# A change to a kernel

A Trainium2 kernel in raw Bass. Each change is traced through the code before it is run; then its result is given, and at the end why.

## The inputs

The reference program's inputs, by name, type and shape:

~~~text
L0_attn_x: float32 [2, 1024, 256]
L0_attn_slope_rate: float32 [16, 1, 1]
L0_attn_W_qkvu: float32 [1024, 256]
L0_attn_W_out: float32 [256, 256]
L0_ffn_wg: float32 [8, 256]
L0_ffn_sh_gate: float32 [512, 256]
L0_ffn_sh_up: float32 [512, 256]
L0_ffn_sh_down: float32 [256, 512]
L0_ffn_ex_gate: float32 [8, 512, 256]
L0_ffn_ex_up: float32 [8, 512, 256]
L0_ffn_ex_down: float32 [8, 256, 512]
L0_c: float32 [2, 256]
L0_wmod: float32 [256, 1536]
~~~

## The kernel

This version passes the check below. Parts that the changes do not touch are left out, as marked.

~~~python
import numpy as np
from contextlib import ExitStack
import concourse.bass as bass
from concourse import mybir
P = 128
B, S, D = 2, 1024, 256
KD = D // P
NH, DH = 16, 16
HP = P // DH
NT = B * S // P
NC = S // P
NE, FF, NSH = 8, 512, 8
KF = FF // P
TOP = 2
PIECE = KD * FF
NPIECE = 3
SLOT = 2 * NPIECE * PIECE
SHARED_AT = NE * SLOT + 4 * NH * P
NG = TOP * NT + NE - 1
ROW = 2 * D + 4
ACC = B * S + P
LN_EPS, RMS_EPS = 1e-5, 1e-6
GT = 4
XPOOL = 3
RT_PICKED, RT_DONE = 17, 35
def build(nc, t):
    f32, bf16, i32, u32 = mybir.dt.float32, mybir.dt.bfloat16, mybir.dt.int32, mybir.dt.uint32
    ALU, ACT, AX = mybir.AluOpType, mybir.ActivationFunctionType, mybir.AxisListType
    ctx = ExitStack()
    with ctx:
        def sb(name, shape, dt=f32):
            return ctx.enter_context(nc.sbuf_tensor(name, shape, dt))
        def sem(name):
            return ctx.enter_context(nc.semaphore(name))
# ... lines 35 to 37 left out
        def in_att(n):
            at[0] += n
            return att[:, at[0] - n:at[0]]
# ... lines 41 to 45 left out
        wqkvu = in_att(KD * 4 * D).rearrange("p (k n) -> p k n", k=KD)
        sp = in_att(NH * P).bitcast(bf16).rearrange("p (a j h n) -> p a j h n", a=2, j=4, h=4)
        utok = in_att(2 * D).rearrange("p (a n) -> p a n", a=2)
        vp = in_att(2 * D).bitcast(bf16).rearrange("p (a b n) -> p a b n", a=2, b=2)
        xres = sb("xres", [P, NT, D])
        h2s = sb("h2s", [P, NT, ROW], bf16)
        w_parts = sb("w_hl", [P, KD * 4 * D])
        w_hl = w_parts[:].bitcast(bf16).rearrange("p (a k n) -> p a k n", a=2, k=KD)
# ... lines 54 to 56 left out
        def keep(name):
            return kept[:, kept_at[name]:kept_at[name] + KEPT_PARTS[name]]
# ... lines 59 to 76 left out
        mv2 = sb("mv2", [P, 2, 2])
        rs2 = sb("rs2", [P, 2, 6])
# ... lines 79 to 83 left out
        def carve(n, dt=f32):
            words = n if dt == f32 else n // 2
            used[0] += words
            return tmp[:, used[0] - words:used[0]] if dt == f32 else tmp[:, used[0] - words:used[0]].bitcast(dt)
        def two(n=D):
            return carve(2 * n).rearrange("p (a n) -> p a n", a=2)
        def two_t():
            return carve(2 * D).rearrange("p (a k n) -> p a k n", a=2, k=KD)
# ... lines 92 to 95 left out
        ytok, sq, yT, xn2, h2, h2T = two(), two(), two_t(), two(), two(), two_t()
# ... lines 97 to 99 left out
        sg = [carve(FF) for _ in range(2)]
# ... lines 101 to 106 left out
        sd = score[:, NH * P:2 * NH * P].rearrange("p (j h n) -> p j h n", j=4, h=4)
        def stage(x, q):
            if isinstance(x, int):
                at_ = (x + 1) * SLOT + 2 * q * PIECE
                return wx[:, at_:at_ + 2 * PIECE].bitcast(f32)
            return wx[:].bitcast(f32)[:, bass.ds((x + 1) * (SLOT // 2) + q * PIECE, PIECE)]
# ... lines 113 to 115 left out
        def route(n, dt=f32):
            rused[0] += n
            a = rt[:, rused[0] - n:rused[0]]
            return a if dt == f32 else a.bitcast(dt)
        def route3(dt=f32):
            return route(NT * NE, dt).rearrange("p (t e) -> p t e", t=NT)
        lm, ex, pr, eq, pick, m1, m2, pr2, pos = (route3() for _ in range(9))
# ... lines 123 to 136 left out
        onesb = sb("onesb", [P, P], bf16)
        jt = sb("jt", [1, NG])
        cbc = h2s[:].rearrange("p t d -> p (t d)").bitcast(f32)[:, KD * 6 * D:KD * (6 * D + B * P)].rearrange(
            "p (k b n) -> p k b n", k=KD, b=B)
        wout = h2s[:].rearrange("p t d -> p (t d)").bitcast(f32)[:, KD * (6 * D + B * P):KD * (7 * D + B * P)].rearrange(
            "p (k n) -> p k n", k=KD)
        ps = ctx.enter_context(nc.psum_tensor("ps", [P, 8, 512], f32))
        tabs = h2T.rearrange("p a k n -> p (a k n)")
        lag, causal, posn = tabs[:, 0:P], tabs[:, P:2 * P], tabs[:, 2 * P:3 * P + 1]
        early = sd.rearrange("p j h n -> p (j h n)").rearrange("p (a b c n) -> p a b c n", a=2, b=B, c=2)
        sgn, mag = early[:, 0], early[:, 1]
        def half(bank, at, n=P):
            return ps[:, bank, at:at + n]
        names = ("w c0 c mod z0 z1 lz v0 a0 v1 a1 v2 p2 v3 mc mr vm va st mv sdv rs nm xn tp he "
                 "qkp kh qkr qe ue "
                 "wo wqh wql hl qf ql qs vp vr vb vl kp kd qd yt yte sh slo s sdm sg oe u umm kvv in_ sq y a r0 r x1 bs mv2 sd2 rc2 nm2 xn2 ha h h2 hi lo "
                 "tb hte lg le out cc ccb ge "
                 "cva cvd cvp fill ws wh wl rt rex rp sc1 sc2 mt2 "
                 "xt xe g u2 sl hh hi2 lo2 ht he2 yd ye acc gw gy meta0").split()
        s = {n: sem("s_" + n) for n in names}
        s_xg = [sem(f"s_xg{i}") for i in range(2)]
        s_x = [sem(f"s_xin{g}") for g in range(NT // GT)]
        s_st = [sem(f"s_st{i}") for i in range(2)]
        s_ld = [sem(f"s_ld{q}") for q in range(NPIECE)]
        s_qb = [sem(f"s_qb{i}") for i in range(2)]
        TURN_BANKS = (0, 1, 6, 7)
        PASSES = ((0, 0), (0, 1), (1, 0))
        block = ctx.enter_context(nc.Block())
        def late(c, b, k):
            c, b = c - (k + 1 - b) // 2, (b + k) % 2
            if isinstance(c, int) and not (0 <= c < NC):
                return None
            return 2 * c + b, c + NC * b, b
        def steps(eng, step, ahead=(), peel=NC):
            for c in range(3):
                for b in range(2):
# ... lines 173 to 177 left out
                for b in range(2):
                    step(c, b)
            for i, (c, b) in enumerate(((NC, 0), (NC, 1), (NC + 1, 0))):
                if ahead and ahead[i]:
                    ahead[i]()
                step(c, b)
        def wait(eng, name, value):
            if not isinstance(value, int) or value > 0:
                eng.wait_ge(s[name] if isinstance(name, str) else name, value)
        def loop(eng, count, body):
            body(0)
            with eng.Fori(1, count) as i:
                body(i)
        def cols(tile):
            return bass.ts(tile, P)
        NF = NT + NG
        LO, MID, HI = 6, NT - 2, NT + 6
        LAST = HI + (NF - HI - 2) // 2 * 2
        def attention_over(e):
            e.wait_ge(s["le"], NT)
            e.wait_ge(s["lo"], NT)
            e.wait_ge(s["kvv"], KD * NT)
        def pipeline(eng, step, between=None, begin=-1):
            for f in range(-1, LO):
                if f >= begin:
                    step(f, f % 2)
                if between:
                    between(f)
            with eng.Fori(LO, MID, 2) as f:
                for j in range(2):
                    step(f + j, j, False)
# ... lines 209 to 215 left out
        def tile_at(f, k, p, routed):
            if isinstance(f, int):
                g = f - k
                return (g, g % 2, g >= NT) if 0 <= g < NF else None
            return f - k, (p - k) % 2, routed
        def late_rows(f):
            return isinstance(f, int) and f == NT - 1
        def inner_free(e, g, routed):
            if routed and not (isinstance(g, int) and g < NT + 2):
                wait(e, "ht", g - NT - 1)
            else:
                wait(e, "yd", g - 1)
        def place(g, p):
            c = (g - p) // 2
            return c + NC * p
        def weights(part, low):
            return low * NPIECE * PIECE + part * PIECE
        @block.sync
        def _(e):
            xin = t["x"].rearrange("(t p) d -> p t d", p=P)
            for g in range(NT // GT):
                e.dma_start(xres[:, GT * g:GT * (g + 1), :], xin[:, GT * g:GT * (g + 1), :]).then_inc(s_x[g], 16)
            e.dma_start(wmod[:], t["wmod"]).then_inc(s["mod"], 16)
            e.dma_start(wqkvu, t["wqkvu"]).then_inc(s["w"], 16)
            e.dma_start(wout, t["wout"]).then_inc(s["wo"], 16)
            for q in range(NPIECE):
                e.dma_start(early_stage[:, q * PIECE:(q + 1) * PIECE], t["wexp"][NSH, :, q, :]).then_inc(s["ws"], 16)
            e.wait_ge(s["ws"], 16 * NPIECE)
            e.wait_ge(s["z0"], 2)
            zeros = qbd[0].rearrange("p k h a n -> p (k h a n)").bitcast(u32)
# ... lines 246 to 254 left out
            def step(c, b):
# ... lines 256 to 259 left out
                if isinstance(c, int) and n == 0:
                    e.wait_ge(s["ql"], 2 * KD * B)
                    e.wait_ge(s["z0"], 2)
                if isinstance(c, int) and n == 2:
                    e.wait_ge(s["ql"], 2 * KD * NT // GT)
                wait(e, "s", 4 * n - 4)
                for h in range(HP):
                    rows = slice(h * DH, (h + 1) * DH)
                    e.dma_start(qbd[b][rows, :, h].rearrange("p k a n -> p k (a n)"),
                                q_hl[rows, :, bass.ds(tile, 1)].rearrange("p k t a n -> p k (t a n)")).then_inc(s_qb[b], 16)
            steps(e, step)
            def load_expert(x):
                for q in range(NPIECE):
                    if x:
                        e.wait_ge(s_ld[q], 16 * x)
                    e.dma_start(stage(x, q), t["wexp"][x, :, q, :]).then_inc(s_ld[q], 16)
            def load_rows(g, p, routed):
                if routed:
# ... lines 278 to 282 left out
                    e.dma_start(xg[p].bitcast(u32).unsqueeze(1),
                                t["xg"].rearrange("(j p) d -> p j d", p=P)[:, bass.ds(row, 1), :]).then_inc(s_xg[p], 16)
                else:
                    if isinstance(g, int) and g < 2:
                        e.wait_ge(s["lo"], g + 1)
                        e.wait_ge(s["tp"], NT)
                    wait(e, "xe", g - 1)
                    e.dma_start(xg[p][:, 0:2 * D].unsqueeze(1), h2s[:, bass.ds(place(g, p), 1), 0:2 * D]).then_inc(s_xg[p], 16)
            def store_shared(g, p):
                wait(e, "ye", g + 1)
                e.dma_start(t["acc"][0:B * S, :].rearrange("(t p) d -> p t d", p=P)[:, bass.ds(place(g, p), 1), :],
                            yb[p].unsqueeze(1)).then_inc(s_st[p], 16)
            load_rows(0, 0, False)
            load_rows(1, 1, False)
            e.wait_ge(s["vp"], NT)
            e.wait_ge(s["qd"], NT)
            e.wait_ge(s["y"], NT)
            e.wait_ge(s["sg"], 4 * NT)
            load_expert(0)
            load_expert(1)
            e.wait_ge(s["lo"], NT)
            for x in range(NE):
                for g in range(2 * x + 2, 2 * x + 4):
# ... lines 306 to 330 left out
        def _(e):
# ... lines 332 to 334 left out
            for k in range(KD):
                e.wait_ge(s["wqh"], k + 1)
                e.tensor_tensor(w_hl[:, 1, k], wqkvu[:, k], w_hl[:, 0, k], ALU.subtract).then_inc(s["wql"], 1)
            for q in range(NPIECE):
                e.wait_ge(s["wh"], q + 1)
                at_ = SHARED_AT
                e.tensor_tensor(wx[:, at_ + weights(q, 1):at_ + weights(q, 1) + PIECE],
                                early_stage[:, q * PIECE:(q + 1) * PIECE],
                                wx[:, at_ + weights(q, 0):at_ + weights(q, 0) + PIECE], ALU.subtract).then_inc(s["wl"], 1)
            def prepare(n, tile, p):
                if isinstance(n, int) and n == 2:
                    e.wait_ge(s["ql"], 2 * KD * NT // GT)
                wait(e, "in_", n - 1)
                parts = q_hl[:, :, bass.ds(tile, 1)]
                e.tensor_tensor(qdec[:, p].unsqueeze(2), parts[:, :, :, 0], parts[:, :, :, 1], ALU.add).then_inc(s["qs"], 1)
                wait(e, "qs", n + 1)
                e.tensor_tensor(qdec[:, p], qdec[:, p], dq[:, :, :], ALU.mult).then_inc(s["qd"], 1)
            def step(c, b):
                nx, me, pp = (late(c, b, k) for k in (-1, 0, 3))
                if me is not None:
                    n, tile, p = me
                    wait(e, "vr", 3 * n + 2)
                    wait(e, "sg", 4 * n - 4)
                    e.tensor_tensor(vp[:, p, 1], vtok[:, p, :], vp[:, p, 0], ALU.subtract).then_inc(s["vl"], 1)
                if pp is not None:
                    w, tile, p = pp
                    wait(e, "xn2", w + 1)
                    e.tensor_tensor(xn2[:, p], xn2[:, p], modr[:, p, 2], ALU.mult).then_inc(s["ha"], 1)
                    wait(e, "ha", w + 1)
                    wait(e, "tb", w - 1)
                    wait(e, "hi", w - 1)
                    e.tensor_tensor(h2[:, p], xn2[:, p], modr[:, p, 1], ALU.add).then_inc(s["h2"], 1)
                if nx is not None:
                    prepare(*nx)
                if pp is not None:
                    wait(e, "hi", w + 1)
                    wait(e, "h2", w + 1)
                    e.tensor_tensor(h2s[:, bass.ds(tile, 1), D:2 * D], h2[:, p:p + 1, :],
                                    h2s[:, bass.ds(tile, 1), 0:D], ALU.subtract).then_inc(s["lo"], 1)
            e.wait_ge(s["ql"], 2 * KD * B)
            e.wait_ge(s["p2"], 1)
            prepare(0, 0, 0)
            steps(e, step, peel=NC - 1)
            attention_over(e)
            e.memset(dst_i[:], 0)
            def split_low(x):
                q = NPIECE - 1
                e.wait_ge(s["cva"], NPIECE * (x + 1))
                wait(e, "cvp", x)
                at_ = x * SLOT
                e.tensor_tensor(wx[:, at_ + weights(q, 1):at_ + weights(q, 1) + PIECE], stage(x, q),
                                wx[:, at_ + weights(q, 0):at_ + weights(q, 0) + PIECE], ALU.subtract).then_inc(s["cvp"], 1)
            def dispatch(which, tiles):
                for n in tiles:
                    e.indirect_dma_start(t["xg"], bass.IndirectOffsetOnAxis(ap=(idx1, idx2)[which][:, n:n + 1], axis=0),
                                         h2s[:, n, :].bitcast(u32), None).then_inc(s[("sc1", "sc2")[which]], 16)
# ... lines 391 to 400 left out
            for g in range(NG):
                e.wait_ge(s["meta0"], g + 1)
                e.wait_ge(s["ye"], NT + g + 1)
                if g:
                    e.wait_ge(s["acc"], 16 * g)
                e.indirect_dma_start(t["acc"], bass.IndirectOffsetOnAxis(ap=dst_i[:, g:g + 1], axis=0),
                                     yb[g % 2], None, compute_op=ALU.add).then_inc(s["acc"], 16)
        @block.scalar
        def _(e):
            e.dma_start(cT[:], t["cT"]).then_inc(s["c0"], 16)
            e.dma_start(kept[:], t["kept"]).then_inc(s["c"], 16)
            e.dma_start(tabs[:, 0:3 * P + 1], t["decay_tables"]).then_inc(s["c"], 16)
            e.dma_start(jt[:], t["jt"]).then_inc(s["cc"], 16)
            e.wait_ge(s["c0"], 16)
            e.activation(cs[:], cT[:], ACT.Silu).then_inc(s["a0"], 1)
            e.wait_ge(s["mv"], NT)
            e.activation(rs1[:, 0, :], mv1[:, :, 1], ACT.Sqrt, bias=epst[:, 0:1]).then_inc(s["sdv"], 1)
            e.wait_ge(s["w"], 16)
            for k in range(KD):
                e.activation(w_hl[:, 0, k], wqkvu[:, k], ACT.Copy).then_inc(s["wqh"], 1)
            e.wait_ge(s["mc"], 1)
            for i in range(NT // GT):
                b, g = i % B, i // B + NT // GT // B * (i % B)
                e.wait_ge(s["tp"], GT * (i + 1))
                for k in range(KD):
                    wait(e, "hl", KD * (i - B) + k + 1 if i >= B else 0)
                    for dst in (whole[:, 2 * b + k], h_hl[:, 0, k, g * GT * P:(g + 1) * GT * P]):
                        e.activation(dst, ps[:, TURN_BANKS[2 * b + k], :], ACT.Identity,
                                     scale=modc[:, 1, k, b:b + 1], bias=modc[:, 0, k, b:b + 1]).then_inc(s["he"], 1)
                if 0 < i <= NPIECE:
                    at_, q = SHARED_AT, i - 1
                    e.wait_ge(s["ws"], 16 * NPIECE)
                    e.activation(wx[:, at_ + weights(q, 0):at_ + weights(q, 0) + PIECE],
                                 early_stage[:, q * PIECE:(q + 1) * PIECE], ACT.Copy).then_inc(s["wh"], 1)
            e.wait_ge(s["v0"], 6)
            e.wait_ge(s["v1"], 2)
            for h in range(NH):
                e.activation(decay[:, h, :], lag[:, :], ACT.Exp, scale=nsl[:, h:h + 1]).then_inc(s["a1"], 1)
            for k in range(KD):
                e.activation(dq[:, k, :], posn[:, 0:P], ACT.Exp, scale=nsl[:, NH + k:NH + k + 1])
                e.activation(bdec[:, k:k + 1], posn[:, P - 1:P], ACT.Exp, scale=nsl[:, NH + k:NH + k + 1]).then_inc(s["a1"], 1)
            e.activation(dk[:, :, :], slr.unsqueeze(2).to_broadcast([P, NH, DH]), ACT.Exp,
                         scale=npos[:, 0:1]).then_inc(s["p2"], 1)
            e.wait_ge(s["wl"], NPIECE)
            def queries_keys(i):
                for b in range(B):
                    g = i + NT // GT // B * b
                    for j in range(2 * KD):
# ... lines 449 to 451 left out
                        if isinstance(done, int) and not done:
                            e.wait_ge(s["hl"], KD * NT // GT)
                        else:
                            e.wait_ge(s["ql"], 2 * KD * done - 2 * KD + j + 1)
                        e.activation(whole[:, j], src, ACT.Silu).then_inc(s["qf"], 1)
                        if j < KD:
                            e.activation(q_hl[:, j, bass.ts(g, GT), 0], src.rearrange("p (t n) -> p t n", t=GT), ACT.Silu).then_inc(s["qe"], 1)
# ... lines 459 to 462 left out
            def step_attention(c, b):
                me, va, pr, pp = (late(c, b, k) for k in range(4))
                def high(j):
                    if me is not None:
                        wait(e, "sdm", 4 * n + j + 1)
                        wait(e, "sg", 4 * n + j - 3)
                        e.activation(sp[:, 0, j], sd[:, j], ACT.Copy).then_inc(s["sh"], 1)
                if me is not None:
                    n, tile, p = me
                    wait(e, "vp", n + 1)
                    wait(e, "sg", 4 * n - 4)
                    wait(e, "u", n - 1)
                    e.activation(vtok[:, p, :], half(0, 0, D), ACT.Copy).then_inc(s["vr"], 1)
                    e.activation(vp[:, p, 0], half(0, 0, D), ACT.Copy).then_inc(s["vr"], 1)
                    wait(e, "y", n - 1)
                    e.activation(utok[:, p], half(0, D, D), ACT.Copy).then_inc(s["vr"], 1)
                if pr is not None:
                    m, _, q = pr
                    wait(e, "yt", m + 1)
                    wait(e, "a", m - 1)
                    e.activation(yT[:, q], half(7, D, D).rearrange("p (k n) -> p k n", k=KD), ACT.Copy).then_inc(s["yte"], 1)
                high(0)
                if pr is not None:
                    wait(e, "sq", m + 1)
                    e.activation(rs2[:, q, 0:1], rs2[:, q, 5:6], ACT.Sqrt, scale=1.0 / D, bias=epst[:, 1:2]).then_inc(s["r0"], 1)
                if pp is not None:
                    w, place_w, r = pp
                    wait(e, "h2", w + 1)
                    e.activation(h2s[:, bass.ds(place_w, 1), 0:D], h2[:, r:r + 1, :], ACT.Copy).then_inc(s["hi"], 1)
                high(1)
                if pp is not None:
                    wait(e, "tb", w + 1)
                    wait(e, "lg", w - 1)
                    e.activation(h2T[:, r], half(4, 0, D).rearrange("p (k n) -> p k n", k=KD), ACT.Copy).then_inc(s["hte"], 1)
                high(2)
                if pr is not None:
                    wait(e, "mv2", m + 1)
                    e.activation(rs2[:, q, 2:3], mv2[:, q, 1:2], ACT.Sqrt, bias=epst[:, 0:1]).then_inc(s["sd2"], 1)
                if va is not None:
                    v, _, q = va
                    wait(e, "y", v + 1)
                    wait(e, "r0", v - 1)
                    e.activation(sq[:, q], half(5, 0, D), ACT.Square, accum_out=rs2[:, q, 5:6]).then_inc(s["sq"], 1)
                high(3)
                if pp is not None:
                    wait(e, "lg", w + 1)
                    e.activation(logit[:, bass.ds(place_w, 1), :], half(4, D, NE).unsqueeze(1), ACT.Copy).then_inc(s["le"], 1)
            def split_high(x, q):
                wait(e, "cvd", NPIECE * x)
                e.wait_ge(s_ld[q], 16 * x + 16)
                e.activation(wx[:, bass.ds(x * SLOT + weights(q, 0), PIECE)], stage(x, q), ACT.Copy).then_inc(s["cva"], 1)
            def step(f, p, routed=None):
                if (y := tile_at(f, 2, p, routed)) and y[2]:
                    g, q, _ = y
                    wait(e, "ht", g - NT + 1)
                    if not isinstance(g, int) or g >= NT + 2:
                        wait(e, "yd", g - 1)
                    e.activation(hsT[q], ps[:, 5, :].bitcast(bf16), ACT.Copy).then_inc(s["he2"], 1)
                if (y := tile_at(f, 2, p, routed)) and y[2]:
                    g, q, _ = y
# ... lines 523 to 525 left out
                    e.activation(gbw[q].unsqueeze(1), modr[:, 0, 3:4, :], ACT.Copy,
                                 scale=wrow[:, 0, bass.ds(g - NT, 1)]).then_inc(s["gw"], 1)
                if (y := tile_at(f, 0, p, routed)):
                    g, q, _ = y
                    shared = not y[2]
                    wait(e, "g", g + 1)
                    wait(e, "hh", g - 1)
                    e.activation(sg[q], ps[:, 1 + 2 * q, :], ACT.Silu).then_inc(s["sl"], 1)
                    if shared and q == 1:
                        split_high((g - 1) // 2, 2)
# ... lines 536 to 539 left out
                    if isinstance(g, int) and g == 0:
                        e.wait_ge(s["a"], NT)
                    e.activation(hs[q][:, 0:FF], hf[q], ACT.Copy).then_inc(s["hi2"], 1)
                    if shared and q == 0 and not (isinstance(g, int) and g == 0):
                        split_high(g // 2, 1)
            def first_inner():
                e.wait_ge(s["u"], NT)
                e.wait_ge(s["in_"], NT)
                step(0, 0)
            def extra(f):
                if f == -1:
                    e.wait_ge(s["rt"], 2)
                    e.activation(ex, lm, ACT.Exp).then_inc(s["rex"], 1)
                if f == 0:
                    split_high(0, 0)
                    split_high(0, 1)
# ... lines 556 to 558 left out
        def _(e):
            e.memset(epst[:, 0:1], LN_EPS).then_inc(s["v1"], 1)
            e.memset(epst[:, 1:2], RMS_EPS).then_inc(s["v1"], 1)
            for g in range(NT // GT):
                e.wait_ge(s_x[g], 16)
                for i in range(GT * g, GT * (g + 1)):
                    e.bn_stats(st1[:, i, :], xres[:, i, :]).then_inc(s["st"], 1)
            e.wait_ge(s["st"], NT)
            for i in range(NT):
# ... lines 568 to 574 left out
            def split_inputs(i):
                b, g = i % B, i // B + NT // GT // B * (i % B)
                for k in range(KD):
                    e.wait_ge(s["he"], 2 * (KD * i + k + 1))
                    part = slice(g * GT * P, (g + 1) * GT * P)
                    e.tensor_tensor(h_hl[:, 1, k, part], whole[:, 2 * b + k], h_hl[:, 0, k, part], ALU.subtract).then_inc(s["hl"], 1)
            def normalise(i):
                for b in range(B):
                    if i:
                        split_inputs(b)
                    for j in range(GT):
                        n = GT * (B * i + b) + j
                        tile = GT * (i + NT // GT // B * b) + j
                        wait(e, "tp", n - 3)
                        e.tensor_scalar(xn[:, j:j + 1, :], xres[:, bass.ds(tile, 1), :], rs1[:, 1, bass.ds(tile, 1)],
                                        rs1[:, 2, bass.ds(tile, 1)], ALU.mult, ALU.add).then_inc(s["xn"], 1)
            normalise(0)
            e.wait_ge(s["c"], 32)
# ... lines 593 to 602 left out
            e.tensor_copy(modc[:, 0], pm[:, 0])
            e.tensor_scalar(modc[:, 1], pm[:, 1], 1.0, None, ALU.add).then_inc(s["mc"], 1)
            normalise(1)
            split_inputs(2)
            split_inputs(3)
            e.wait_ge(s["mr"], 2)
            for b in range(B):
                src = ps[:, 2 + 2 * b:4 + 2 * b, :].rearrange("p a (c n) -> p (a c) n", c=2)
                e.tensor_copy(modr[:, b, 1:2, :], src[:, 1:2])
                e.tensor_scalar(modr[:, b, 2:3, :], src[:, 2:3], 1.0, None, ALU.add).then_inc(s["vm"], 1)
                for j in (0, 3):
                    e.tensor_scalar(sgn[:, b, j // 3, :], src[:, j], 0.0, 2.0, ALU.is_ge, ALU.mult).then_inc(s["va"], 1)
                    e.wait_ge(s["va"], 2 * b + j // 3 + 1)
                    e.scalar_tensor_tensor(out=mag[:, b, j // 3, :], in0=sgn[:, b, j // 3, :], scalar=-1.0,
                                           in1=src[:, j], op0=ALU.add, op1=ALU.mult).then_inc(s["vb"], 1)
            e.wait_ge(s["vb"], 2 * B)
            e.tensor_scalar(mag, mag, 0.25, None, ALU.max).then_inc(s["vb"], 1)
            e.wait_ge(s["vb"], 2 * B + 1)
            for b in range(B):
                for j in (0, 3):
                    e.scalar_tensor_tensor(out=modr[:, b, j, :], in0=sgn[:, b, j // 3, :], scalar=-1.0,
                                           in1=mag[:, b, j // 3, :], op0=ALU.add, op1=ALU.mult).then_inc(s["vm"], 1)
            e.wait_ge(s["vm"], 3 * B)
            e.wait_ge(s["wo"], 16)
            for b in range(B):
                e.tensor_tensor(woutg[:, b], wout, modr[:, b, 0:1, :].to_broadcast([P, KD, D]), ALU.mult).then_inc(s["v3"], 1)
            e.wait_ge(s["a1"], NH)
            e.tensor_tensor(decay, decay, causal[:, :].unsqueeze(1).to_broadcast([P, NH, P]), ALU.mult).then_inc(s["lz"], 1)
            with e.Fori(0, NT // GT // B) as i:
                for b in range(B):
                    g = i + NT // GT // B * b
                    for j in range(2 * KD):
                        e.wait_ge(s["qe"], 2 * KD * (B * i + b) + j + 1)
                        e.wait_ge(s["qf"], 2 * KD * (B * i + b) + j + 1)
                        if j < KD:
                            parts = q_hl[:, j, bass.ts(g, GT)]
                            e.tensor_tensor(parts[:, :, 1], whole[:, j].rearrange("p (t n) -> p t n", t=GT),
                                            parts[:, :, 0], ALU.subtract).then_inc(s["ql"], 1)
                        else:
                            e.tensor_tensor(k_hl[:, 1, j - KD, bass.ts(g, GT * P)], whole[:, j],
                                            k_hl[:, 0, j - KD, bass.ts(g, GT * P)], ALU.subtract).then_inc(s["ql"], 1)
            e.wait_ge(s["lz"], 1)
            e.wait_ge(s["p2"], 1)
            e.wait_ge(s["z1"], 1)
            def scores(n, j):
                wait(e, "s", 4 * n + j + 1)
                wait(e, "slo", 4 * n + j - 3)
                e.tensor_tensor(sd[:, j], ps[:, 2 + j % 2, :].rearrange("p (h n) -> p h n", h=4),
                                decay[:, 4 * j:4 * j + 4, :], ALU.mult).then_inc(s["sdm"], 1)
            def low(n, j):
                wait(e, "sh", 4 * n + j + 1)
                e.tensor_tensor(sp[:, 1, j], sd[:, j], sp[:, 0, j], ALU.subtract).then_inc(s["slo"], 1)
            def step_attention(c, b):
                me, va, pr = late(c, b, 0), late(c, b, 1), late(c, b, 2)
                if pr is not None:
                    m, mt, q = pr
                if va is not None:
                    v, _, r = va
                    wait(e, "u", v + 1)
                    e.tensor_tensor(um, half(6, 0, D).rearrange("p (k n) -> p k n", k=KD), headm[:], ALU.mult).then_inc(s["umm"], 1)
                if me is not None:
                    n, tile, p = me
                    wait(e, "kp", n + 1)
                    wait(e, "u", n - 1)
                    e.tensor_tensor(kdec[:, p, :], half(1, 0, D), dk[:].rearrange("p h d -> p (h d)"), ALU.mult).then_inc(s["kd"], 1)
                if va is not None:
                    wait(e, "umm", v + 1)
                    wait(e, "in_", v + 1)
                    for k in range(KD):
                        e.scalar_tensor_tensor(out=kv[:, r, k, :], in0=kv[:, r, k, :], scalar=bdec[:, k:k + 1],
                                               in1=um[:, k, :], op0=ALU.mult, op1=ALU.add).then_inc(s["kvv"], 1)
                if me is not None:
                    scores(n, 0)
                    scores(n, 1)
                    low(n, 0)
                if pr is not None:
                    wait(e, "r0", m + 1)
                    e.reciprocal(rs2[:, q, 1:2], rs2[:, q, 0:1]).then_inc(s["r"], 1)
                    wait(e, "r", m + 1)
                    wait(e, "a", m + 1)
                    e.scalar_tensor_tensor(out=xres[:, bass.ds(mt, 1), :], in0=half(7, 0, D).unsqueeze(1), scalar=rs2[:, q, 1:2],
                                           in1=xres[:, bass.ds(mt, 1), :], op0=ALU.mult, op1=ALU.add).then_inc(s["x1"], 1)
                    wait(e, "x1", m + 1)
                if me is not None:
                    low(n, 1)
                    scores(n, 2)
                if pr is not None:
                    e.bn_stats(st2[:, q, :], xres[:, bass.ds(mt, 1), :]).then_inc(s["bs"], 1)
                    wait(e, "bs", m + 1)
                    wait(e, "nm2", m - 1)
                if me is not None:
                    low(n, 2)
                if pr is not None:
                    e.bn_aggr(mv2[:, q, :], st2[:, q, :]).then_inc(s["mv2"], 1)
                if va is not None:
                    wait(e, "sg", 4 * v + 4)
                    wait(e, "vr", 3 * v + 3)
                    wait(e, "yt", v - 1)
                    e.tensor_tensor(ytok[:, r], half(5, 0, D), utok[:, r], ALU.mult).then_inc(s["y"], 1)
                if me is not None:
                    scores(n, 3)
                if pr is not None:
                    wait(e, "sd2", m + 1)
                    e.reciprocal(rs2[:, q, 3:4], rs2[:, q, 2:3]).then_inc(s["rc2"], 1)
                    wait(e, "rc2", m + 1)
                    e.scalar_tensor_tensor(out=rs2[:, q, 4:5], in0=mv2[:, q, 0:1], scalar=-1.0, in1=rs2[:, q, 3:4],
                                           op0=ALU.mult, op1=ALU.mult).then_inc(s["nm2"], 1)
                    wait(e, "nm2", m + 1)
                    wait(e, "h2", m - 1)
                    e.tensor_scalar(xn2[:, q:q + 1, :], xres[:, bass.ds(mt, 1), :], rs2[:, q, 3:4], rs2[:, q, 4:5],
                                    ALU.mult, ALU.add).then_inc(s["xn2"], 1)
                if me is not None:
                    low(n, 3)
            count = [0]
            def link(ins):
                ins.then_inc(s["rt"], 1)
                count[0] += 1
                e.wait_ge(s["rt"], count[0])
            def over(a):
                return a.unsqueeze(2).to_broadcast([P, NT, NE])
            def routing():
                revb = rev[:, :].unsqueeze(1).to_broadcast([P, NT, NE])
                yield link(e.tensor_reduce(mx, logit[:], AX.X, ALU.max))
                yield link(e.tensor_tensor(lm, logit[:], over(mx), ALU.subtract))
                e.wait_ge(s["rex"], 1)
                yield link(e.tensor_reduce(sm, ex, AX.X, ALU.add))
                yield link(e.reciprocal(rsm, sm))
                yield link(e.tensor_tensor(pr, ex, over(rsm), ALU.mult))
                def first_largest(probs, largest, mark, onehot):
                    yield link(e.tensor_reduce(largest, probs, AX.X, ALU.max))
                    yield link(e.tensor_tensor(eq, probs, over(largest), ALU.is_equal))
                    yield link(e.tensor_tensor(pick, eq, revb, ALU.mult))
                    yield link(e.tensor_reduce(mark, pick, AX.X, ALU.max))
                    yield link(e.tensor_tensor(onehot, revb, over(mark), ALU.is_equal))
# ... lines 737 to 768 left out
            def split_low(x, q):
                wait(e, "cvd", NPIECE * x)
                e.wait_ge(s["cva"], NPIECE * x + q + 1)
                if q == 1:
                    wait(e, "cvp", min(x, XPOOL) if isinstance(x, int) else XPOOL)
                e.tensor_tensor(wx[:, bass.ds(x * SLOT + weights(q, 1), PIECE)], stage(x, q),
                                wx[:, bass.ds(x * SLOT + weights(q, 0), PIECE)], ALU.subtract).then_inc(
                                    s["cvd"], 2 if q == 1 and isinstance(x, int) and x < XPOOL else 1)
            def take_rows(f, p, routed):
# ... lines 778 to 782 left out
                if (y := tile_at(f, -1, p, routed)) and y[2]:
# ... lines 784 to 792 left out
                    e.scalar_tensor_tensor(out=dst_i[:, j], in0=m[:, 1:2], scalar=-1.0, in1=zer[:, 0:1],
                                           op0=ALU.add, op1=ALU.add).then_inc(s["meta0"], 1)
            def step(f, p, routed=None):
                if not late_rows(f):
                    take_rows(f, p, routed)
                if (y := tile_at(f, 1, p, routed)):
                    g, q, _ = y
                    wait(e, "hi2", g + 1)
                    e.tensor_tensor(hs[q][:, FF:2 * FF], hf[q], hs[q][:, 0:FF], ALU.subtract).then_inc(s["lo2"], 1)
                if (y := tile_at(f, 0, p, routed)):
                    g, q, _ = y
# ... lines 804 to 807 left out
                    wait(e, "sl", g + 1)
                    e.tensor_tensor(hf[q], ps[:, 2 + 2 * q, :], sg[q], ALU.mult).then_inc(s["hh"], 1)
                    if shared and q == 0 and not (isinstance(g, int) and g == 0):
                        split_low(g // 2, 0)
                    if shared and q == 1 and not (isinstance(g, int) and g < 2 * XPOOL):
                        split_low((g - 1) // 2, 2)
                if (y := tile_at(f, 3, p, routed)):
                    g, q, _ = y
                    if y[2]:
                        r = g - NT
                        wait(e, "gw", r + 1)
                        e.scalar_tensor_tensor(out=gbw[q].unsqueeze(1), in0=modr[:, 1, 3:4, :], scalar=wrow[:, 1, bass.ds(r, 1)],
                                               in1=gbw[q].unsqueeze(1), op0=ALU.mult, op1=ALU.add).then_inc(s["gy"], 1)
                        wait(e, "yd", g + 1)
                        wait(e, "gy", g + 1)
# ... lines 823 to 827 left out
                    else:
                        wait(e, s_st[q], 8 * (g - q))
                        wait(e, "yd", g + 1)
                        if isinstance(g, int) and g == 0:
                            e.wait_ge(s["h2"], NT)
                        e.tensor_tensor(yb[q], ps[:, 6 + q, 0:D], modr[:, q, 3, :], ALU.mult).then_inc(s["gy"], 1)
                        wait(e, "gy", g + 1)
                        e.tensor_tensor(yb[q].unsqueeze(1), yb[q].unsqueeze(1), xres[:, bass.ds(place(g, q), 1), :],
                                        ALU.add).then_inc(s["ye"], 1)
                if late_rows(f):
                    take_rows(f, p, routed)
            def first_rows():
                e.wait_ge(s["u"], NT)
                step(-1, 1)
            def first_inner():
                e.wait_ge(s["in_"], NT)
                e.wait_ge(s["kvv"], KD * NT)
                step(0, 0)
            steps(e, step_attention, (first_rows, None, first_inner))
# ... lines 847 to 850 left out
            def extra(f):
                for _ in range(share[f]):
                    next(todo, None)
                if f == 0:
                    split_low(0, 0)
# ... lines 856 to 858 left out
        def _(e):
            def turn(i):
                for b in range(B):
                    for j in range(GT):
                        n = GT * (B * i + b) + j
                        e.wait_ge(s["xn"], n + 1)
                        if j == 0:
                            wait(e, "he", 2 * KD * (B * i + b - 1))
                        for k in range(KD):
                            ins = e.transpose(half(TURN_BANKS[2 * b + k], j * P), xn[:, j, k * P:(k + 1) * P], ident[:])
                        ins.then_inc(s["tp"], 1)
# ... lines 870 to 887 left out
            ins.then_inc(s["mr"], 1)
            e.wait_ge(s["wql"], KD)
            def project(i):
                for b in range(B):
                    g = i + NT // GT // B * b
                    for j in range(2 * KD):
# ... lines 894 to 898 left out
                        if isinstance(done, int) and j == 0:
                            e.wait_ge(s["hl"], KD * (done + 1))
                        for n in range(3 * KD):
                            kk, (a, w) = n // 3, PASSES[n % 3]
# ... lines 903 to 905 left out
            project(0)
            e.wait_ge(s["hl"], KD * NT // GT)
            with e.Fori(1, NT // GT // B) as i:
                project(i)
            e.wait_ge(s["qe"], 2 * KD * NT // GT - 2)
            e.wait_ge(s["ql"], 2 * KD * B)
            e.wait_ge(s["v3"], B)
            def qk(n, tile, p, j):
                wait(e, "sdm", 4 * n + j - 1)
                if j == 0:
                    wait(e, s_qb[p], 16 * HP * (tile - NC * p + 1))
                k = j // 2
                for i, (a, w) in enumerate(PASSES):
                    ins = e.matmul(ps[:, 2 + j % 2, :].rearrange("p (h n) -> p h n", h=4), k_hl[:, w, k, cols(tile)],
                                   qbd[p][:, k, 4 * (j % 2):4 * (j % 2) + 4, a, :], start=i == 0, stop=i == 2)
                ins.then_inc(s["s"], 1)
            def inter(n, p):
                wait(e, "sq", n)
                wait(e, "y", n)
                wait(e, "qd", n + 1)
                wait(e, "kvv", KD * (n - 1))
                wait(e, "vl", n + 1)
                for k in range(KD):
                    ins = e.matmul(half(5, k * P), qdec[:, p, k, :], kv[:, p, k, :], start=k == 0, stop=False,
                                   skip_group_check=True)
                ins.then_inc(s["in_"], 1)
            def values(n, p, j):
                wait(e, "slo", 4 * n + j + 1)
                for h in range(4 * j, 4 * j + 4):
                    for i, (a, v) in enumerate(PASSES):
                        ins = e.matmul(half(5, h * DH, DH), sp[:, a, j, h % 4, :], vp[:, p, v, h * DH:(h + 1) * DH],
                                       start=False, stop=i == 2, skip_group_check=True)
                ins.then_inc(s["sg"], 1)
            def step_attention(c, b):
                me, va, pr, pp = (late(c, b, k) for k in range(4))
                if me is not None:
                    n, tile, p = me
                    wait(e, "vr", 3 * n)
                    if isinstance(c, int) and n == 2:
                        e.wait_ge(s["ql"], 2 * KD * NT // GT)
                    for i in range(3 * KD):
                        k, (a, w) = i // 3, PASSES[i % 3]
                        ins = e.matmul(ps[:, 0, :], h_hl[:, a, k, cols(tile)], w_hl[:, w, k, 2 * D:4 * D],
                                       start=i == 0, stop=i == 3 * KD - 1)
                    ins.then_inc(s["vp"], 1)
                    wait(e, "kd", n)
                    for k in range(KD):
                        for a in range(2):
                            ins = e.matmul(half(1, k * P), k_hl[:, a, k, cols(tile)], identb[:], start=a == 0, stop=a == 1)
                    ins.then_inc(s["kp"], 1)
                if va is not None:
                    v, _, r = va
                    inter(v, r)
                for j in range(4):
                    if va is not None:
                        values(v, r, j)
                    if me is not None:
                        qk(n, tile, p, j)
                    if j == 0 and pr is not None:
                        m, _, q = pr
                        wait(e, "y", m + 1)
                        wait(e, "x1", m)
                        for k in range(KD):
                            ins = e.transpose(half(7, D + k * P), ytok[:, q, k * P:(k + 1) * P], ident[:])
                        ins.then_inc(s["yt"], 1)
                    if j == 1 and pr is not None:
                        wait(e, "yte", m + 1)
                        for k in range(KD):
                            ins = e.matmul(half(7, 0, D), yT[:, q, k, :], woutg[:, q, k, :], start=k == 0, stop=k == KD - 1)
                        ins.then_inc(s["a"], 1)
                    if j == 2 and pp is not None:
                        w, _, r2 = pp
                        wait(e, "h2", w + 1)
                        wait(e, "le", w)
                        for k in range(KD):
                            ins = e.transpose(half(4, k * P), h2[:, r2, k * P:(k + 1) * P], ident[:])
                        ins.then_inc(s["tb"], 1)
                if me is not None:
                    wait(e, "kd", n + 1)
                    wait(e, "umm", n)
                    wait(e, "vr", 3 * n + 1)
                    if isinstance(c, int) and n == 0:
                        e.wait_ge(s["qe"], 2 * KD * NT // GT)
                    for k in range(KD):
                        ins = e.matmul(half(6, k * P), kdec[:, p, k * P:(k + 1) * P], vtok[:, p, k * P:(k + 1) * P],
                                       start=True, stop=True)
                    ins.then_inc(s["u"], 1)
                if pp is not None:
                    wait(e, "hte", w + 1)
                    for k in range(KD):
                        ins = e.matmul(half(4, D), h2T[:, r2, k, :], wg[:, k, :], start=k == 0, stop=k == KD - 1)
                    ins.then_inc(s["lg"], 1)
            def turn_rows(g, p, routed):
                wait(e, s_xg[p], 8 * (g - p) + 16)
                wait(e, "xe", g)
                for m in range(4):
                    ins = e.transpose(ps[:, 0, 0:D].bitcast(bf16)[:, m * P:(m + 1) * P], xg[p][:, m * P:(m + 1) * P], identb[:])
                ins.then_inc(s["xt"], 1)
            def slot(g, routed):
                if not routed:
                    return SHARED_AT
                return e.value_load(slot_of[0:1, bass.ds(g - NT, 1)], min_val=0, max_val=(NE - 1) * SLOT)
# ... lines 1008 to 1030 left out
            def turn_inner(g, p):
                wait(e, "lo2", g + 1)
                wait(e, "he2", g - NT)
                for m in range(2 * KF):
                    ins = e.transpose(ps[:, 5, :].bitcast(bf16)[:, m * P:(m + 1) * P], hs[p][:, m * P:(m + 1) * P], identb[:])
                ins.then_inc(s["ht"], 1)
# ... lines 1037 to 1067 left out
            def rank(f):
                if f != 1:
                    return
                e.wait_ge(s["rt"], RT_PICKED)
                e.matmul(half(5, 0, NT * NE), ustrict[:], picked, start=True, stop=False, skip_group_check=True)
                for k in range(1, NT):
                    e.matmul(half(5, k * NE, (NT - k) * NE), onesb[:], picked[:, 0:(NT - k) * NE],
                             start=False, stop=False, skip_group_check=True)
                for k in range(NT):
                    ins = e.matmul(half(5, NT * NE, NE), onesb[:], picked[:, k * NE:(k + 1) * NE],
                                   start=False, stop=k == NT - 1, skip_group_check=True)
                ins.then_inc(s["rp"], 1)
            def first_rows():
                e.wait_ge(s["vr"], 3 * NT)
                step(-1, 1)
            def first_gate_up():
                e.wait_ge(s["kd"], NT)
                e.wait_ge(s["sdm"], 4 * NT)
                step(0, 0)
# ... lines 1087 to 1090 left out
KEPT_PARTS = dict(ident=P, ones=P, slr=NH, slc=KD, headm=KD * P, wg=KD * P, rev=NE, tok1=NT, dummy=1)
KEPT = sum(KEPT_PARTS.values())
def constants():
# ... lines 1094 to 1096 left out
    return dict(
        lag=np.maximum(m[None, :] - m[:, None], 0).astype(f),
        causal=(m[None, :] >= m[:, None]).astype(f),
        posn=np.concatenate([np.tile(m + 1, (P, 1)), (P - 1 - m)[:, None]], 1).astype(f),
# ... lines 1101 to 1103 left out
        rev=np.tile(NE - np.arange(NE), (P, 1)).astype(f),
# ... lines 1105 to 1109 left out
    def rows(w):
        return np.ascontiguousarray(w.reshape(-1, P, w.shape[-1]).transpose(1, 0, 2))
# ... lines 1112 to 1118 left out
        wqkvu=rows(i["L0_attn_W_qkvu"].T),
# ... lines 1120 to 1133 left out
def kernel(**inputs):
# ... lines 1135 to 1138 left out
    t = {n: nc.dram_tensor("in_" + n, a.shape, mybir.dt.from_np(a.dtype), kind="ExternalInput").ap()
         for n, a in arrays.items()}
    t["xg"] = nc.dram_tensor("dispatched", [NG * P, ROW // 2], mybir.dt.uint32).ap()
    t["acc"] = nc.dram_tensor("expert_sum", [ACC, D], mybir.dt.float32).ap()
    t["out"] = nc.dram_tensor("out", [B * S, D], mybir.dt.float32, kind="ExternalOutput").ap()
# ... lines 1144 to 1147 left out
~~~

## The check

Each version is built for the chip and then run in the instruction-level simulator with its race detector on. The run must end, and the outputs must be finite and agree with the reference within bounds. A version can fail by a data race, a semaphore race, a deadlock, NaN or inf, wrong values, a read of memory that it has not written, or a refusal by the build. The simulator fills memory that was never written with NaN and refuses most reads of bytes that still belong to an earlier tile. The race detector takes semaphore waits and drains, with what follows from them, as order. Queue order serves between TensorE's matmuls and transposes, except in the row-tile case below; on another engine it does not order a compute instruction's write after an earlier compute instruction's read, whatever the distance. It also counts as data races, when nothing orders them, two engines on one PSUM bank and 32-partition quadrant, reads included; two matmuls from different row tiles of one tiling mode into one bank and quadrant; and two Pool instructions in which different Q7 cores both read or both write the same 16 partitions, the cores being counted from each operand's start partition. A wait on an engine's compute instruction covers its earlier compute instructions. Most reads of SBUF or PSUM bytes last written under another tensor's name are refused, padding included.

## Change 1, to the kernel above

~~~diff
--- before.py
+++ after.py
@@ -149,7 +149,7 @@
             return ps[:, bank, at:at + n]
         names = ("w c0 c mod z0 z1 lz v0 a0 v1 a1 v2 p2 v3 mc mr vm va st mv sdv rs nm xn tp he "
                  "qkp kh qkr qe ue "
-                 "wo wqh wql hl qf ql qs vp vr vb vl kp kd qd yt yte sh slo s sdm sg oe u umm kvv in_ sq y a r0 r x1 bs mv2 sd2 rc2 nm2 xn2 ha h h2 hi lo "
+                 "wo wqh wql hl qf ql qs vp vr vb vl kp kd qd yt yte sh slo slp s sdm sg oe u umm kvv in_ sq y a r0 r x1 bs mv2 sd2 rc2 nm2 xn2 ha h h2 hi lo "
                  "tb hte lg le out cc ccb ge "
                  "cva cvd cvp fill ws wh wl rt rex rp sc1 sc2 mt2 "
                  "xt xe g u2 sl hh hi2 lo2 ht he2 yd ye acc gw gy meta0").split()
@@ -190,6 +190,14 @@
                 body(i)
         def cols(tile):
             return bass.ts(tile, P)
+        def low(eng, n, j):
+            wait(eng, "sh", 4 * n + j + 1)
+            eng.tensor_tensor(sp[:, 1, j], sd[:, j], sp[:, 0, j], ALU.subtract).then_inc(s["slp" if j == 1 else "slo"], 1)
+        def lows_done(eng, n, j):
+            if j == 1:
+                wait(eng, "slp", n + 1)
+            else:
+                wait(eng, "slo", 3 * n + (1, None, 2, 3)[j])
         NF = NT + NG
         LO, MID, HI = 6, NT - 2, NT + 6
         LAST = HI + (NF - HI - 2) // 2 * 2
@@ -364,6 +372,8 @@
                     wait(e, "tb", w - 1)
                     wait(e, "hi", w - 1)
                     e.tensor_tensor(h2[:, p], xn2[:, p], modr[:, p, 1], ALU.add).then_inc(s["h2"], 1)
+                if me is not None:
+                    low(e, n, 1)
                 if nx is not None:
                     prepare(*nx)
                 if pp is not None:
@@ -415,9 +425,6 @@
             e.activation(cs[:], cT[:], ACT.Silu).then_inc(s["a0"], 1)
             e.wait_ge(s["mv"], NT)
             e.activation(rs1[:, 0, :], mv1[:, :, 1], ACT.Sqrt, bias=epst[:, 0:1]).then_inc(s["sdv"], 1)
-            e.wait_ge(s["w"], 16)
-            for k in range(KD):
-                e.activation(w_hl[:, 0, k], wqkvu[:, k], ACT.Copy).then_inc(s["wqh"], 1)
             e.wait_ge(s["mc"], 1)
             for i in range(NT // GT):
                 b, g = i % B, i // B + NT // GT // B * (i % B)
@@ -427,8 +434,11 @@
                     for dst in (whole[:, 2 * b + k], h_hl[:, 0, k, g * GT * P:(g + 1) * GT * P]):
                         e.activation(dst, ps[:, TURN_BANKS[2 * b + k], :], ACT.Identity,
                                      scale=modc[:, 1, k, b:b + 1], bias=modc[:, 0, k, b:b + 1]).then_inc(s["he"], 1)
-                if 0 < i <= NPIECE:
-                    at_, q = SHARED_AT, i - 1
+                if i < KD:
+                    e.wait_ge(s["w"], 16)
+                    e.activation(w_hl[:, 0, i], wqkvu[:, i], ACT.Copy).then_inc(s["wqh"], 1)
+                for q in ((), (), (0,), (1, 2))[i]:
+                    at_ = SHARED_AT
                     e.wait_ge(s["ws"], 16 * NPIECE)
                     e.activation(wx[:, at_ + weights(q, 0):at_ + weights(q, 0) + PIECE],
                                  early_stage[:, q * PIECE:(q + 1) * PIECE], ACT.Copy).then_inc(s["wh"], 1)
@@ -504,6 +514,11 @@
                     wait(e, "r0", v - 1)
                     e.activation(sq[:, q], half(5, 0, D), ACT.Square, accum_out=rs2[:, q, 5:6]).then_inc(s["sq"], 1)
                 high(3)
+                if pr is not None:
+                    wait(e, "nm2", m + 1)
+                    wait(e, "h2", m - 1)
+                    e.activation(xn2[:, pr[2]:pr[2] + 1, :], xres[:, bass.ds(pr[1], 1), :], ACT.Identity,
+                                 scale=rs2[:, pr[2], 3:4], bias=rs2[:, pr[2], 4:5]).then_inc(s["xn2"], 1)
                 if pp is not None:
                     wait(e, "lg", w + 1)
                     e.activation(logit[:, bass.ds(place_w, 1), :], half(4, D, NE).unsqueeze(1), ACT.Copy).then_inc(s["le"], 1)
@@ -646,12 +661,10 @@
             e.wait_ge(s["z1"], 1)
             def scores(n, j):
                 wait(e, "s", 4 * n + j + 1)
-                wait(e, "slo", 4 * n + j - 3)
+                if not isinstance(n, int) or n:
+                    lows_done(e, n - 1, j)
                 e.tensor_tensor(sd[:, j], ps[:, 2 + j % 2, :].rearrange("p (h n) -> p h n", h=4),
                                 decay[:, 4 * j:4 * j + 4, :], ALU.mult).then_inc(s["sdm"], 1)
-            def low(n, j):
-                wait(e, "sh", 4 * n + j + 1)
-                e.tensor_tensor(sp[:, 1, j], sd[:, j], sp[:, 0, j], ALU.subtract).then_inc(s["slo"], 1)
             def step_attention(c, b):
                 me, va, pr = late(c, b, 0), late(c, b, 1), late(c, b, 2)
                 if pr is not None:
@@ -674,7 +687,7 @@
                 if me is not None:
                     scores(n, 0)
                     scores(n, 1)
-                    low(n, 0)
+                    low(e, n, 0)
                 if pr is not None:
                     wait(e, "r0", m + 1)
                     e.reciprocal(rs2[:, q, 1:2], rs2[:, q, 0:1]).then_inc(s["r"], 1)
@@ -684,14 +697,13 @@
                                            in1=xres[:, bass.ds(mt, 1), :], op0=ALU.mult, op1=ALU.add).then_inc(s["x1"], 1)
                     wait(e, "x1", m + 1)
                 if me is not None:
-                    low(n, 1)
                     scores(n, 2)
                 if pr is not None:
                     e.bn_stats(st2[:, q, :], xres[:, bass.ds(mt, 1), :]).then_inc(s["bs"], 1)
                     wait(e, "bs", m + 1)
                     wait(e, "nm2", m - 1)
                 if me is not None:
-                    low(n, 2)
+                    low(e, n, 2)
                 if pr is not None:
                     e.bn_aggr(mv2[:, q, :], st2[:, q, :]).then_inc(s["mv2"], 1)
                 if va is not None:
@@ -707,12 +719,8 @@
                     wait(e, "rc2", m + 1)
                     e.scalar_tensor_tensor(out=rs2[:, q, 4:5], in0=mv2[:, q, 0:1], scalar=-1.0, in1=rs2[:, q, 3:4],
                                            op0=ALU.mult, op1=ALU.mult).then_inc(s["nm2"], 1)
-                    wait(e, "nm2", m + 1)
-                    wait(e, "h2", m - 1)
-                    e.tensor_scalar(xn2[:, q:q + 1, :], xres[:, bass.ds(mt, 1), :], rs2[:, q, 3:4], rs2[:, q, 4:5],
-                                    ALU.mult, ALU.add).then_inc(s["xn2"], 1)
                 if me is not None:
-                    low(n, 3)
+                    low(e, n, 3)
             count = [0]
             def link(ins):
                 ins.then_inc(s["rt"], 1)
@@ -930,7 +938,7 @@
                                    skip_group_check=True)
                 ins.then_inc(s["in_"], 1)
             def values(n, p, j):
-                wait(e, "slo", 4 * n + j + 1)
+                lows_done(e, n, j)
                 for h in range(4 * j, 4 * j + 4):
                     for i, (a, v) in enumerate(PASSES):
                         ins = e.matmul(half(5, h * DH, DH), sp[:, a, j, h % 4, :], vp[:, p, v, h * DH:(h + 1) * DH],
~~~

### Trace

1. The diff, hunk by hunk.
   - `names` gains `slp`.
   - `low` and `lows_done` become shared. Sub-block j=1 counts on `slp`; j=0, 2, 3 count on `slo`, three per tile.
   - Pool `step` gains `low(e, n, 1)` (reads `sd[:, 1]` and `sp[:, 0, 1]`, writes `sp[:, 1, 1]`).
   - Scalar: the `w_hl[:, 0, k]` copies move into the `he` loop, and the shared-weight copies move to i=2 and i=3.
   - Scalar gains the `xn2` activation after `high(3)`.
   - Vector `scores` waits through `lows_done(n - 1, j)`. Vector loses `low(n, 1)`, the `xn2` `tensor_scalar` and its waits on `nm2` m+1 and `h2` m-1.
   - PE `values` waits through `lows_done`.

2. Semaphores. One is added. The printed lists hold well under 200 names, and the Trainium skill's overview gives 256 per core. Printed increments of `slp` come from Pool only, of `slo` from Vector only and of `xn2` from Scalar only, so no printed wait mixes two incrementing engines.

3. Do the new counts name the right instruction? Vector issues lows 0, 2, 3 per tile.
   - Tile 0: `slo` becomes 1, 2, 3. `3 * n + (1, None, 2, 3)[j]` gives 1, 2, 3 for j=0, 2, 3.
   - Tile 7: 22, 23, 24. Tile 15: 46, 47, 48.
   - `slp` n+1 gives 1, 8, 16.
   - `scores(n, j)` used 4n+j-3, which is low j of tile n-1; the new call names the same one. n=0 is skipped, and a loop expression always waits. The counts agree.

4. Does Pool's `low` race on `sd[:, 1]`? The write comes from Vector `scores(n, 1)` with `sdm`. `high(1)` waits `sdm` 4n+2 and increments `sh`; Pool waits `sh` 4n+2. So the read follows the write. The next writer, `scores(n+1, 1)`, waits `slp` n+1, which also covers Scalar's read because Pool had waited on `sh`.

5. The same for `sp`. `sp[:, 1, 1]` for tile n overwrites what PE `values(n-1, 1)` read: Pool's `sh` wait follows `high(1)`, which had waited `sg` 4n-2, exactly `values(n-1, 1)`. `sp[:, 0, 1]`, read by Pool for tile n-1, is rewritten by `high(1)` of tile n after `sdm` 4n+2, whose `scores(n, 1)` had waited `slp` n. PE reads `sp[:, 1, 1]` after `slp` v+1. At n=0, `sh` 2 follows `sdm` and `s`, and so PE's `wql` wait, Pool's last reads of `wqkvu`. Every link is semaphore-carried.

6. Is the Pool instruction legal? All operands are SBUF, start at partition 0 and span 128 partitions; mixed fp32 and bf16 is what `vl` already uses. Each core keeps its own 16 partitions, so no cross-core overlap arises. No PSUM operand appears. It closes here.

7. Could Pool's position deadlock? In step n Pool issues `vl`, `ha`, `h2` for w=n-3, then `low(n, 1)`, `prepare(n+1)`, then `lo`. Scalar issues `hi` before `high(1)`, and `hi` waits `h2` w+1, which Pool produced before `low`. `high(1)` needs `sdm` 4n+2 and `sg` 4n-2. These need PE step n, whose `values(n-1, 1)` needs `slp` n from Pool step n-1. PE `inter(n-1)` needs `qd` n and `vl` n, also from Pool step n-1. Nothing in step n before `high(1)` needs `slp` n+1. For n=3: `slp` 3 from step 2, `sh` 14, then `slp` 4, without a cycle.

8. Does Scalar's `xn2` deadlock? In step n, m=n-2. It waits `nm2` n-1, produced by Vector in step n after `sd2`, which Scalar issued between `high(2)` and `sq`. Vector also passes `y` (`sg` 4n, PE step n) and `scores(n, 3)`, already needed by `high(3)`. Pool wants `xn2` n-2 in step n, produced by Scalar in step n-1. `h2` m-1 = n-3 was met one step earlier. At m=0 the `h2` value is -1 and is skipped. At step 17, m=15, `nm2` 16 is the final count. No cycle.

9. Operands of that activation: `pr[1]` and `pr[2]` are used rather than `q`, which `v, _, q = va` has overwritten. `xres` was updated at `x1` earlier on Vector, and the `nm2` wait covers it. `rs2` columns 3 and 4 are [P, 1] fp32 in SBUF; the Trainium skill's ScalarE page gives scale and bias as such operands and out = func(scale·in + bias). The formula equals the removed `ALU.mult, ALU.add`.

10. Who may overwrite these while Scalar reads? `rs2[:, q, 3:4]` is next written by `rc2` for m+2, after `sd2` m+3; that Sqrt follows `xn2` of m on Scalar, and a wait on an engine's compute instruction covers its earlier compute instructions. Column 4 follows `rc2`. The `xn2` slot is rewritten after `h2` m-1, which covers Pool's `ha` and `h2` on tile m-2.

11. What did Vector's removed waits also cover? `mv2` and `st2` reuse, and on Vector that of `rs2` columns 3 and 4, is held by `wait(e, "nm2", m - 1)`, which stays before `bn_aggr`. In the next phase, `hf[0]` is written after `sl` 1; Scalar's `sl` follows its own `nm2` 16 and `h2` 14 waits, so that order is inherited. `yb` waits `h2` NT. Reuse of `sd` or `sp` bytes: Vector waits `sg` 64 at v=15 before `first_inner`, and `load_expert` waits `sg` 4·NT; `sg` implies `slp` 16. The first `take_rows` body and several carve lines are left out, so the place of its destination is not checked.

12. The `w_hl` move. NT // GT = 4, so the tuple has one entry per trip: i=0 and i=1 copy k=0 and 1; i=2 copies piece 0; i=3 pieces 1 and 2. `wh` reaches 3 in order 0, 1, 2, as Pool's q+1 expects. Pool waits `wqh` 2, then `wh`; PE waits `wql` 2 before `project(0)`. Could trips 0 and 1 need `wql`? They need `tp` 4 and 8, from `normalise(0)`, and `mc`. Trips 2 and 3 need `hl` from `split_inputs(0)` and `(1)`, which need only `he`. Vector's `mr` comes from PE before the `wql` wait. Part of PE's line-up there is left out; no printed line closes a loop.

13. Does the delayed reading meet an overwrite? Pool read `wqkvu` after `wqh` already, and still does; `sp` was shown ordered after it. `early_stage` reads still end before Scalar's `wait_ge(s["wl"], NPIECE)`.

14. Weighing. The riskiest new access is Pool's write of `sp[:, 1, 1]` against PE's previous reads, closed by `high(1)` waiting `sg` 4n-2 and Pool waiting `sh` 4n+2. The riskiest moved read is Scalar's of `rs2`, closed by `sd2`. Rounding changes are tiny. The remaining doubt is aliasing in the left-out carves. The forecast is a pass.

Verdict before the run: it passes the check (chance of passing: 86 in 100).

### Result

The version passed the check.

## Why change 1 passed

A near version deadlocked:

~~~text
DeadlockException: Deadlock detected!
simulate(): machine quiescent with 47 timeline(s) still parked — deadlock:
  core 0 I-119: parked on SemWait { wait: SyncWait { sync_type: semaphore, id: 150, ant_name: Some("s_s"), wait_mode: sem_ge_imm, wait_value: Some(16), wait_reg: None }, receive_overhead_ns: 0 }
  core 0 I-1282: parked on SemWait { wait: SyncWait { sync_type: semaphore, id: 172, ant_name: Some("s_h2"), wait_mode: sem_ge_imm, wait_value: Some(1), wait_reg: None }, receive_overhead_ns: 8 }
[cut]
~~~

From that version to this one:

~~~diff
--- before.py
+++ after.py
@@ -365,5 +365,4 @@
                     wait(e, "sg", 4 * n - 4)
                     e.tensor_tensor(vp[:, p, 1], vtok[:, p, :], vp[:, p, 0], ALU.subtract).then_inc(s["vl"], 1)
-                    low(e, n, 1)
                 if pp is not None:
                     w, tile, p = pp
@@ -374,4 +373,6 @@
                     wait(e, "hi", w - 1)
                     e.tensor_tensor(h2[:, p], xn2[:, p], modr[:, p, 1], ALU.add).then_inc(s["h2"], 1)
+                if me is not None:
+                    low(e, n, 1)
                 if nx is not None:
                     prepare(*nx)
~~~

It holds because Pool adds `low(e, n, 1)` after `h2`, not before it. In a middle step, Pool holds tile n and the older tile w = n-3. Scalar first issues the `hi` copy behind `wait(e, "h2", w + 1)`, and only then `high(1)`, which raises `sh` to 4n+2. Pool's `low` waits for exactly that value. With `e.tensor_tensor(h2[:, p], xn2[:, p], modr[:, p, 1], ALU.add)` ahead of `low`, `h2` needs no `sh` of the same step, and the chain ends.

The near version put `low(e, n, 1)` straight after `vl`. At n=3, w=0, Pool waits `sh` 14, Scalar waits `h2` 1 before `high(1)`, and that `h2` stands behind Pool's wait. The message's `s_h2` wait with value 1 is likely Scalar's `hi` (PE's `tb` waits the same value). Its `s_s` wait for 16 fits sync's `4 * n - 4` at n=5, which is downstream; Vector stops before `scores(3, 3)`, at the `sh` 15 wait of `low(e, n, 2)`. The list is cut, so Pool's `sh` wait is not shown.

The rule comes from the code: each engine meets its waits in program order, so an instruction that another engine's earlier wait needs must not stand behind a wait on that engine's later one.

On a chip. No chip run of this version is shown, and a pass in the simulator leaves that open.

The trace in hindsight. The forecast was right. Step 7 decided it: `hi` waits `h2` w+1, "which Pool produced before `low`".

Two side claims are false. Step 7 says `inter(n-1)` needs "`qd` n and `vl` n, also from Pool step n-1"; `prepare` runs one tile ahead, so `qd` n comes from step n-2 (before `steps` for tile 0), and only `vl` n from step n-1. Step 11 says that `st2` reuse is held by `wait(e, "nm2", m - 1)`; `bn_stats` rewrites `st2` before that wait, and the `wait(e, "x1", m + 1)` ahead of `bn_stats` gives the order. Step 11's order of Scalar's `sl` after its `nm2` 16 wait rests on where Scalar runs `first_inner`, which is not printed.

Steps 11, 12 and 14 left doubts on unprinted lines (carves, PE's start); the run settles them for the simulator only.

To carry over. When an instruction moves to another in-order engine with a wait on a third, list what that third engine waits for before the awaited increment, and check that the new host issues those producers ahead of the moved instruction.
